# A change to a kernel

A Trainium2 kernel in Tile for eight cores. Each change is traced through the code before it is run; then its result is given, and at the end why.

## The inputs

From the reference program:

~~~python
kernel_name = 'mk_macaron_d2_jaxref_r8_201f1c'
~~~

The reference program's inputs, by name, type and shape, before any split over the cores:

~~~text
L0_attn_hidden_states: bfloat16 [4, 512, 256]
L0_attn_Wq: bfloat16 [256, 1024]
L0_attn_Wk: bfloat16 [256, 1024]
L0_attn_Wv: bfloat16 [256, 256]
L0_attn_Wg: bfloat16 [256, 256]
L0_attn_Wgk0: bfloat16 [256, 16]
L0_attn_Wgk1: bfloat16 [16, 1024]
L0_attn_bgk1: bfloat16 [1024]
L0_attn_g_norm_w: bfloat16 [32]
L0_attn_Wo: bfloat16 [256, 256]
L0_ffn_gate_weight: bfloat16 [64, 256]
L0_ffn_Wg: bfloat16 [64, 176, 256]
L0_ffn_Wu: bfloat16 [64, 176, 256]
L0_ffn_Wd: bfloat16 [64, 256, 176]
L0_ffn_Sg: bfloat16 [352, 256]
L0_ffn_Su: bfloat16 [352, 256]
L0_ffn_Sd: bfloat16 [256, 352]
L1_attn_W_q: bfloat16 [256, 2048]
L1_attn_W_kv_down: bfloat16 [256, 64]
L1_attn_W_kv_up: bfloat16 [64, 2048]
L1_attn_W_o: bfloat16 [2048, 256]
L1_ffn_Wr: bfloat16 [256, 8]
L1_ffn_We: bfloat16 [8, 256, 256]
L1_ffn_be: bfloat16 [8, 256]
~~~

## The kernel

This version passes the check below. Parts that the changes do not touch are left out, as marked.

~~~python
import concourse.bass as bass
from concourse import mybir
BF = mybir.dt.bfloat16
F32 = mybir.dt.float32
I32 = mybir.dt.int32
F16 = mybir.dt.float16
FR = mybir.dt.float32r
AF = mybir.ActivationFunctionType
ALU = mybir.AluOpType
AX = mybir.AxisListType
G8 = [list(range(8))]
A8 = ("core_a", "core_b", "hbm")
STAGE = 99
def input_shard_spec():
    return {
        "L0_attn_hidden_states": (("core_a", "core_b"), "hbm", None),
        "L0_ffn_Wg": (A8, None, None),
        "L0_ffn_Wu": (A8, None, None),
        "L0_ffn_Wd": (A8, None, None),
        "L1_attn_W_q": (None, A8),
        "L1_attn_W_kv_up": (None, A8),
        "L1_attn_W_o": (A8, None),
    }
class K:
    def __init__(self, tc, ins, outs, wp, sp, pp, dp):
        self.tc, self.nc, self.ins, self.outs = tc, tc.nc, ins, outs
        self.wp, self.sp, self.pp, self.dp = wp, sp, pp, dp
        self.pid = tc.nc.partition_id()
    def ps(self, shape, dt=F32, tag="ps", bufs=None):
        kw = {} if bufs is None else {"bufs": bufs}
        return self.pp.tile(shape, dt, tag=tag, name=tag, **kw)
    def w(self, shape, dt, name):
        return self.wp.tile(shape, dt, name=name, tag=name)
    def t(self, shape, dt, name, bufs=None, tag=None):
        kw = {} if bufs is None else {"bufs": bufs}
        return self.sp.tile(shape, dt, name=name, tag=tag or name, **kw)
    def consts0(self):
        nc = self.nc
        g = nc.gpsimd
        self.identf = self.w([128, 128], F32, "identf")
        g.memset(self.identf[:], 1.0)
        g.affine_select(out=self.identf[:], in_=self.identf[:], pattern=[[-1, 128]], compare_op=ALU.is_equal,
                        fill=0.0, base=0, channel_multiplier=1)
        self.eps = self.w([128, 1], F32, "eps")
        g.memset(self.eps[:], 1e-5)
        self.mhalf = self.w([128, 16], F32, "mhalf")
        g.memset(self.mhalf[:], -0.5)
        self.ident = self.w([128, 128], BF, "ident")
        nc.scalar.copy(self.ident[:], self.identf[:])
    def consts(self):
        nc = self.nc
        g = nc.gpsimd
        def tri(name, pattern_step, cm, base, dt=BF):
            t = self.w([128, 128], dt, name)
            g.memset(t[:], 1.0)
            g.affine_select(out=t[:], in_=t[:], pattern=[[pattern_step, 128]], compare_op=ALU.is_ge, fill=0.0,
                            base=base, channel_multiplier=cm)
            return t
        self.Uin = tri("Uin", 1, -1, 0)
# ... lines 60 to 71 left out
        self.Sio = self.w([128, 96], F32, "Sio")
        g.iota(self.Sio[:], pattern=[[1, 96]], base=0, channel_multiplier=0, allow_small_or_imprecise_dtypes=True)
        self.pio = self.w([128, 1], F32, "pio")
        g.iota(self.pio[:], pattern=[[0, 1]], base=0, channel_multiplier=1, allow_small_or_imprecise_dtypes=True)
        self.is95 = self.w([128, 1], F32, "is95")
        g.tensor_scalar(self.is95[:], self.pio[:], 95.0, None, op0=ALU.is_equal)
        self.tokb = self.w([128, 1], F32, "tokb")
        ti = self.w([128, 8], F32, "ti")
        g.iota(ti[:], pattern=[[-2048, 8]], base=0, channel_multiplier=128, allow_small_or_imprecise_dtypes=True)
        g.tensor_tensor(ti[:], ti[:], self.blk[:], op=ALU.mult)
        for h in (4, 2):
            g.tensor_tensor(ti[:, 0:h], ti[:, 0:h], ti[:, h:2 * h], op=ALU.add)
        g.tensor_tensor(self.tokb[:], ti[:, 0:1], ti[:, 1:2], op=ALU.add)
    def consts2(self):
        nc = self.nc
        g = nc.gpsimd
        self.ident16 = self.w([128, 128], F16, "ident16")
        g.tensor_copy(self.ident16[:], self.identf[:])
        self.onesf = self.w([128, 256], F32, "onesf")
        g.memset(self.onesf[:], 1.0)
# ... lines 92 to 97 left out
        self.ebase = self.w([128, 64], F32, "ebase")
        g.iota(self.ebase[:], pattern=[[96, 64]], base=0, channel_multiplier=0, allow_small_or_imprecise_dtypes=True)
        f15 = self.w([128, 15], F32, "f15")
        g.memset(f15[:], 0.0)
        g.memset(f15[:, 0:7], 1.0)
        self.before = self.w([128, 8], F32, "before")
# ... lines 104 to 115 left out
        self.UG = self.w([128, 128], FR, "UG")
        g.tensor_scalar(self.UG[:], ug[:], mid[:], None, op0=ALU.subtract)
        self.zero = self.w([128, 128], FR, "zero")
        g.tensor_scalar(self.zero[:], ug[:], 0.0, None, op0=ALU.mult)
        self.midb = self.w([128, 2], FR, "midb")
        g.tensor_copy(self.midb[:], mid[:].broadcast_to([128, 2]))
# ... lines 122 to 144 left out
    def gate_sync(self, src):
        self.ngate = getattr(self, "ngate", 0) + 1
        d = self.dp.tile([1, src.shape[-1]], src.dtype, name="gate%d" % self.ngate, tag="gate%d" % self.ngate)
        return self.nc.sync.dma_start(out=d[:], in_=src).ins
    def loads1(self):
        nc, I = self.nc, self.ins
        q = nc.sync
        q.dma_start(out=self.sgu[:, 0], in_=I["L0_ffn_Sg"][:].rearrange("(m p) h -> p m h", p=88))
        q.dma_start(out=self.sgu[:, 1], in_=I["L0_ffn_Su"][:].rearrange("(m p) h -> p m h", p=88))
        q.dma_start(out=self.sd, in_=I["L0_ffn_Sd"][:].rearrange("(p j) m -> p j m", j=2))
    def loads_fold(self):
        nc, I = self.nc, self.ins
        self.mWq = self.ldw("L1_attn_W_q", 256)
        self.mWup = self.w([64, 256], BF, "mWup")
        nc.sync.dma_start(out=self.mWup[:], in_=I["L1_attn_W_kv_up"][:])
        self.mWo = self.ldw("L1_attn_W_o", 256)
    def ldw(self, name, n, dt=BF):
        t = self.w([128, 2, n], dt, "w_" + name)
        (self.nc.sync if dt == BF else self.nc.gpsimd).dma_start(
            out=t[:], in_=self.ins[name][:].rearrange("(j p) n -> p j n", p=128))
        return t
    def loads_gla(self, *after):
# ... lines 167 to 172 left out
        V, A = nc.vector.tensor_copy, nc.scalar.copy
        jobs, o = [], 0
        for key, n in (("Wgk0", 16), ("Wgk1", 1024), ("Wv", 256), ("Wg", 256), ("Wo", 256)):
            src = I["L0_attn_" + key]
            if key == "Wgk1":
# ... lines 178 to 181 left out
                o += n
            else:
                t = self.w([128, 2, n], FR, "w_L0_attn_" + key)
                sv = stb[:, o:o + 2 * n].rearrange("p (j n) -> p j n", j=2)
# ... lines 186 to 198 left out
    def late_loads(self):
        with self.tc.issue_after(self.gate_sync(self.x[0:1, 1])):
            self.loads_l1()
    def loads_l1(self):
# ... lines 203 to 208 left out
        q.dma_start(out=self.be[:], in_=I["L1_ffn_be"][:])
        self.We = self.w([128, 8, 2, 256], BF, "We")
        q.dma_start(out=self.We[:], in_=I["L1_ffn_We"][:].rearrange("e (j p) f -> p e j f", p=128))
        g = nc.gpsimd.tensor_copy(self.w([1, 8], F32, "lg_")[:], self.x[0:1, 1, 0:8])
        with self.tc.issue_after(g.ins):
            self.mWkd = ld("L1_attn_W_kv_down", 64, FR)
    def prep_gate(self):
        nc = self.nc
        p = self.ps([128, 2, 64], BF)
        for j in range(2):
            nc.tensor.transpose(p[:, j], self.gw[:, j * 128:(j + 1) * 128], self.ident[:64, :64])
        self.gwT = self.w([128, 2, 64], F32, "gwT")
        nc.scalar.copy(self.gwT[:], p[:])
    def prep_gu(self):
        nc = self.nc
        self.wguT = self.w([128, 8, 2, 2, 2, 88], BF, "wguT")
        for e in range(8):
            p = self.ps([128, 2, 2, 2, 88], BF)
            for gi, src in ((0, self.wg), (1, self.wu)):
                for j in range(2):
                    for mt in range(2):
                        nc.tensor.transpose(p[:, gi, j, mt], src[:, e, mt, j * 128:(j + 1) * 128],
                                            self.ident[:88, :88])
            nc.scalar.copy(self.wguT[:, e], p[:])
    def prep_d(self, es):
        nc = self.nc
        if es[0] == 0:
            self.wdT = self.w([88, 8, 2, 256], BF, "wdT")
        for e in es:
            p2 = self.ps([88, 2, 2, 128], BF)
            for mt in range(2):
                for j in range(2):
                    nc.tensor.transpose(p2[:, mt, j], self.wd[:, e, j, mt * 88:(mt + 1) * 88], self.ident[:])
            nc.scalar.copy(self.wdT[:, e].rearrange("p m (h j) -> p m j h", j=2), p2[:])
    def prep_shared(self):
        nc = self.nc
        self.sguT = self.w([128, 2, 2, 4, 88], BF, "sguT")
        for gi in range(2):
            p = self.ps([128, 2, 4, 88], BF)
            for j in range(2):
                for mt in range(4):
                    nc.tensor.transpose(p[:, j, mt], self.sgu[:, gi, mt, j * 128:(j + 1) * 128], self.ident[:88, :88])
            nc.scalar.copy(self.sguT[:, gi], p[:])
        self.sdT = self.w([88, 4, 256], BF, "sdT")
        p = self.ps([88, 4, 2, 128], BF)
        for mt in range(4):
            for j in range(2):
                nc.tensor.transpose(p[:, mt, j], self.sd[:, j, mt * 88:(mt + 1) * 88], self.ident[:])
        nc.scalar.copy(self.sdT[:].rearrange("p m (h j) -> p m j h", j=2), p[:])
    def prep_mha(self, *after):
# ... lines 259 to 261 left out
        for h in range(2):
            for j in range(2):
                nc.tensor.transpose(p[:, h, j], self.mWq[:, j, h * 128:(h + 1) * 128], self.ident[:])
        nc.any.tensor_copy(WqT[:].rearrange("p h d -> p (h d)"), p[:].rearrange("p h j d -> p (h j d)"))
        WuT = self.w([128, 2, 64], BF, "WuT")
        p = self.ps([128, 2, 64], BF)
        for h in range(2):
            nc.tensor.transpose(p[:, h], self.mWup[:, h * 128:(h + 1) * 128], self.ident[:64, :64])
        nc.any.tensor_copy(WuT[:], p[:])
        fold = self.w([128, 256], FR, "fold")
        fold2 = self.w([128, 256], F16, "fold2")
        p = self.ps([128, 2, 2, 64])
        for j in range(2):
            for h in range(2):
                nc.tensor.matmul(p[:, j, h], lhsT=WqT[:, h, j * 128:(j + 1) * 128], rhs=WuT[:, h], start=True, stop=True)
        nc.any.tensor_copy(fold[:], p[:].rearrange("p j h l -> p (j h l)"))
        p = self.ps([128, 256])
        for h in range(2):
            nc.tensor.matmul(p[h * 64:(h + 1) * 64, :], lhsT=WuT[:, h], rhs=self.mWo[:, h], start=True, stop=True)
        nc.any.tensor_copy(fold2[:], p[:])
        self.myfold, self.myfold2 = fold, fold2
    def share_folds(self):
        self.fold = self.w([128, 8, 256], FR, "foldall")
        self.allgather(self.fold, self.myfold, "f1")
        self.fold2 = self.w([128, 8, 256], F16, "foldall2")
        self.allgather(self.fold2, self.myfold2, "f2")
    def allgather(self, every, mine, stream):
        tc = self.tc
        with tc.collective(replica_groups=G8, shared_outs=[every[:]], sems=1, stream=stream) as cc:
            (s,) = cc.sems
            cc.remote_dma_broadcast_einops(every[:], mine[:], remote_sem=s, repeat="R p f -> S p R f")
            cc.wait_inc(s, 16, acquire=[every[:]])
    def mm(self, out, pairs):
        for i, (l, r) in enumerate(pairs):
            ins = self.nc.tensor.matmul(out, lhsT=l, rhs=r, start=(i == 0), stop=(i == len(pairs) - 1))
        return ins
    def rpow(self, out, var, eps, n):
        ve = self.t([128, n], F32, "ve%d" % n, bufs=2)
        self.nc.vector.tensor_scalar(ve[:], var, eps, None, op0=ALU.add)
        self.nc.gpsimd.tensor_tensor(out, ve[:], self.mhalf[:, :n], op=ALU.pow)
    def ract(self, out, var, eps, n, scale=1.0):
        S = self.nc.scalar
        ve = self.t([128, n], F32, "va%d" % n, bufs=2)
        S.activation(ve[:], var, AF.Ln, bias=self.eps[:], scale=scale)
        S.activation(out, ve[:], AF.Exp, scale=-0.5)
    def layernorm(self, dt, src=None, act=True):
        nc, x = self.nc, self.x if src is None else src
        st = self.t([128, 2, 6], F32, "bnst")
        mv = self.t([128, 2, 2], F32, "bnmv")
        rs = self.t([128, 2], F32, "rstd")
        xn = self.t([128, 2, 256], dt, "xnf")
        for n in range(2):
            nc.vector.bn_stats(st[:, n], x[:, n])
            nc.vector.bn_aggr(mv[:, n], st[:, n])
            (self.ract if act else self.rpow)(rs[:, n:n + 1], mv[:, n, 1:2], 1e-5, 1)
            nc.vector.tensor_scalar(xn[:, n], x[:, n], mv[:, n, 0:1], rs[:, n:n + 1], op0=ALU.subtract, op1=ALU.mult)
        return xn
    def transpose_f32(self, xn, dt=BF):
        nc = self.nc
        p = self.ps([128, 2, 256])
        for n in range(2):
            for j in range(2):
                nc.tensor.transpose(p[:, j, n * 128:(n + 1) * 128], xn[:, n, j * 128:(j + 1) * 128], self.identf[:])
        xT32 = self.t([128, 2, 256], F32, "xT32")
        nc.scalar.copy(xT32[:], p[:])
        xT = self.t([128, 2, 256], dt, "xT")
        nc.vector.tensor_copy(xT[:], p[:])
        return xT32, xT
    def transpose_fr(self, xn, name="xTr"):
        nc = self.nc
        xT = self.t([128, 2, 256], FR, name, tag="xT32")
        for n in range(2):
            p = self.ps([128, 2, 128])
            for j in range(2):
                nc.tensor.transpose(p[:, j], xn[:, n, j * 128:(j + 1) * 128], self.identf[:])
            (nc.vector.tensor_copy if n == 0 else nc.scalar.copy)(xT[:, :, n * 128:(n + 1) * 128], p[:])
        return xT
    def table(self, name, after):
        with self.tc.issue_after(after.ins):
            self.nc.scalar.preload_act_table_set(name)
    def moe(self, layer):
        nc, tc, x = self.nc, self.tc, self.x
        V, S, P = nc.vector, nc.scalar, nc.gpsimd
        hp = layer == 0
        DT = F32 if hp else F16
        HT = BF if hp else F16
        xn = self.layernorm(F32, self.xb if hp else None, act=not hp)
        if hp:
            xnb = xn
        else:
            xnb = self.t([128, 2, 256], F16, "xnb")
            S.copy(xnb[:], xn[:])
# ... lines 354 to 365 left out
        for n in range(2):
            pT = self.ps([128, 2, 128])
            for j in range(2):
                nc.tensor.transpose(pT[:, j], xn[:, n, j * 128:(j + 1) * 128], self.identf[:])
            (V.tensor_copy if n == 0 else S.copy)(xT32[:, :, n * 128:(n + 1) * 128], pT[:])
        for n in range(2):
            for j in range(2):
# ... lines 373 to 384 left out
        for n in range(2):
            V.tensor_scalar(mask[:, n], tmp[:, n], v8[:, n, 5:6], None, op0=ALU.is_ge)
        mall = self.t([128, 8, 128], BF, "mall%d" % layer, tag="mall" if layer else "on")
        with tc.collective(replica_groups=G8, shared_outs=[mall[:]], sems=1, stream="m%d" % layer) as cc:
            (sm_,) = cc.sems
            cc.remote_dma_broadcast_einops(mall[:], mask[:].rearrange("p n e -> p (n e)"), remote_sem=sm_,
# ... lines 391 to 393 left out
        with tc.issue_after(mp.ins):
            dx = self.dp.tile([2048, 256], DT, name="dx%d" % layer, tag="dx%d" % layer)
            with tc.collective(replica_groups=G8, shared_outs=[dx[:]], sems=1, stream="x%d" % layer) as ccx:
                (smx,) = ccx.sems
                ccx.remote_dma_broadcast_einops(dx[:].rearrange("(r n p) d -> p r n d", r=8, p=128), xnb[:],
                                                remote_sem=smx, repeat="R p n d -> S p R n d")
                ccx.wait_inc(smx, 16, acquire=[dx[:]])
        nmx = self.t([128, 2], F32, "nmx")
        V.tensor_scalar(nmx[:], v8[:, :, 0], -1.0, None, op0=ALU.mult)
        ex = self.t([128, 2, 72], F32, "ex")
        sm = self.t([128, 2], F32, "sm")
# ... lines 405 to 418 left out
        M = self.t([128, 8, 16], BF, "M")
        V.tensor_copy(M[:], mall[:].rearrange("p r (n e) -> p (r n) e", n=2)[:, :, bass.ds(self.pid * 8, 8)]
                      .rearrange("p i e -> p e i"))
        pc = self.ps([128, 128])
        nc.tensor.matmul(pc[:], lhsT=M[:].rearrange("p e i -> p (e i)"), rhs=self.Uin[:], start=True, stop=True)
        R = self.t([128, 131], BF, "R")
        V.tensor_copy(R[:, 0:128], pc[:])
# ... lines 426 to 447 left out
        for g0, ne in ((0, 2), (2, 3), (5, 3)):
# ... lines 449 to 461 left out
            for k in range(ne):
                cmp = self.t([96, 128], BF, "cmp", bufs=2)
                V.tensor_scalar(cmp[:], pg[:, k, 0:128], r[:, k:k + 1], 0.0, op0=ALU.is_le, op1=ALU.add,
                                accum_out=jj[:, k:k + 1])
            lastv = V.tensor_tensor(idx[:, g0:g0 + ne], gx[:, :ne, 2], jj[:, :ne], op=ALU.add)
            for e in range(g0, g0 + ne):
                lastg = P.indirect_dma_start(buf[:, e], None, dx[:], bass.IndirectOffsetOnAxis(ap=idx[:, e:e + 1], axis=0))
        if hp:
            self.prep_d([0, 1, 2, 3])
        do = self.dp.tile([6144, 256], DT, name="do%d" % layer, tag="do%d" % layer)
        dov = do[:].rearrange("(r e s) h -> s r e h", r=8, s=96)
        ob = self.t([96, 8, 256], DT, "ob", tag="T4")
        idm = self.identf if hp else self.ident16
        bTs, aTs = {}, {}
        def ex_t(e):
            pt = self.ps([128, 2, 96], DT)
            for j in range(2):
                nc.tensor.transpose(pt[:, j], buf[:, e, j * 128:(j + 1) * 128], idm[:96, :96])
            bT = self.t([128, 2, 96], HT, "bT", bufs=3)
            bTs[e] = [bT]
            if hp:
                (V.tensor_copy if e < 2 else S.copy)(bT[:], pt[:])
                bTl = self.t([128, 2, 96], BF, "bTl", bufs=3)
                V.tensor_tensor(bTl[:], pt[:], bT[:], op=ALU.subtract)
                bTs[e].append(bTl)
            else:
                V.tensor_copy(bT[:], pt[:])
        def ex_gu(e):
            p = self.ps([88, 2, 2, 96])
            for gi in range(2):
                for mt in range(2):
                    self.mm(p[:, gi, mt], [(self.wguT[:, e, gi, j, mt], bp[:, j]) for j in range(2) for bp in bTs[e]])
            sg = self.t([88, 2, 96], F32, "sg", bufs=2)
            S.activation(sg[:], p[:, 0], AF.Silu)
            a = self.t([88, 2, 96], HT, "a", bufs=3)
            aTs[e] = [a]
            if hp:
                a32 = self.t([88, 2, 96], F32, "a32", bufs=2)
                V.tensor_tensor(a32[:], sg[:], p[:, 1], op=ALU.mult)
                S.copy(a[:], a32[:])
                al = self.t([88, 2, 96], BF, "al", bufs=3)
                V.tensor_tensor(al[:], a32[:], a[:], op=ALU.subtract)
                aTs[e].append(al)
            else:
                V.tensor_tensor(a[:], sg[:], p[:, 1], op=ALU.mult)
        with tc.collective(replica_groups=G8, shared_outs=[do[:]], sems=1, stream="o%d" % layer) as cc:
            (sm_,) = cc.sems
            def ex_d(e):
                p = self.ps([96, 256])
                lp = self.mm(p[:], [(ap[:, mt], self.wdT[:, e, mt]) for mt in range(2) for ap in aTs[e]])
                ls = S.copy(ob[:, e], p[:])
                if e in (0, 2, 4, 6, 7):
                    f = e - 1 if e in (2, 4, 6) else e
                    cc.remote_dma_broadcast_einops(dov[:, :, f:e + 1], ob[:, f:e + 1], remote_sem=sm_,
                                                   repeat="R s e h -> S s R e h", exact_deps=True)
                return lp, ls
            with tc.manual_schedule(engines={mybir.EngineType.PE}):
                for i in range(8 + 2):
                    if i < 8:
                        ex_t(i)
                    if hp and 2 <= i < 6:
                        self.prep_d([i + 2])
                    if 1 <= i < 9:
# ... lines 525 to 527 left out
            with tc.issue_after(lastv.ins):
# ... lines 529 to 535 left out
                for r in range(8):
                    for n in range(2):
                        nc.tensor.matmul(pp_[:], lhsT=self.ones[:], rhs=mw[:, r, n * 64:(n + 1) * 64].unsqueeze(1).broadcast_to([128, 2, 64]),
                                         start=(r == 0 and n == 0), stop=False)
                nc.tensor.matmul(pp_[:, 1], lhsT=self.ones[:], rhs=mask[:, 0], start=False, stop=False, skip_group_check=True)
                nc.tensor.matmul(pp_[:], lhsT=self.Ust[:], rhs=mask[:], start=False, stop=True)
                sl = self.t([128, 2, 64], F32, "sl")
                V.scalar_tensor_tensor(sl[:], pp_[:], 95.0, self.ebase[:].unsqueeze(1).broadcast_to([128, 2, 64]), op0=ALU.min, op1=ALU.add)
# ... lines 544 to 552 left out
            with tc.issue_after(lastp.ins), tc.issue_after(lasts.ins):
# ... lines 554 to 558 left out
                if hp:
                    V.tensor_tensor(xTl[:], xT32[:], xT[:], op=ALU.subtract)
                xparts = [xT, xTl] if hp else [xT]
                aS = self.t([88, 4, 256], HT, "aS", tag="gate")
                aSl = self.t([88, 4, 256], BF, "aSl", tag="v")
                for mt in range(4):
                    p = self.ps([88, 2, 256])
                    for gi in range(2):
                        self.mm(p[:, gi], [(self.sguT[:, gi, j, mt], xp[:, j]) for j in range(2) for xp in xparts])
                    sg = self.t([88, 256], F32, "sgS", bufs=2)
                    self.lastsilu = S.activation(sg[:], p[:, 0], AF.Silu)
                    if hp:
                        a32 = self.t([88, 256], F32, "aS32", bufs=2)
                        V.tensor_tensor(a32[:], sg[:], p[:, 1], op=ALU.mult)
                        S.copy(aS[:, mt], a32[:])
                        V.tensor_tensor(aSl[:, mt], a32[:], aS[:, mt], op=ALU.subtract)
                    else:
                        V.tensor_tensor(aS[:, mt], sg[:], p[:, 1], op=ALU.mult)
                pS = self.ps([128, 2, 256])
                for n in range(2):
                    self.mm(pS[:, n], [(ap[:, mt, n * 128:(n + 1) * 128], self.sdT[:, mt])
                                       for mt in range(4) for ap in ([aS, aSl] if hp else [aS])])
                V.scalar_tensor_tensor(x[:], pS[:], 0.5, self.xb[:] if hp else x[:], op0=ALU.mult, op1=ALU.add)
            cc.wait_inc(sm_, 80, acquire=[do[:]])
        if hp:
            g = self.gate_sync(do[0:1, 0:64])
            with tc.issue_after(g):
                self.loads_gla()
            with tc.issue_after(lasts.ins), tc.issue_after(lastp.ins):
                self.prep_mha()
        self.table("natural_log_exp_and_others", self.lastsilu)
        yk = self.t([128, 12, 256], DT, "yk", tag="T2")
        for n in range(2):
            for k in range(6):
                P.indirect_dma_start(yk[:, n * 6 + k], None, do[:], bass.IndirectOffsetOnAxis(ap=ik[:, n, k:k + 1], axis=0))
                V.scalar_tensor_tensor(x[:, n], yk[:, n * 6 + k], wk[:, n, k:k + 1], x[:, n], op0=ALU.mult, op1=ALU.add)
    def gla(self):
        nc, tc, x = self.nc, self.tc, self.x
        V, S, P = nc.vector, nc.scalar, nc.gpsimd
        xn = self.layernorm(F32)
        xT = self.transpose_fr(xn)
        pz = self.ps([16, 256])
        for j in range(2):
            nc.tensor.matmul(pz[:], lhsT=self.Wgk0[:, j], rhs=xT[:, j], start=(j == 0), stop=(j == 1))
        z1 = self.t([17, 256], FR, "z1")
        P.tensor_copy(z1[:], self.onesf[0:17, :])
        lz = V.tensor_copy(z1[0:16, :], pz[:])
        lzp = P.tensor_copy(self.t([1, 8], F32, "lzp")[:], z1[0:1, 0:8].bitcast(F32))
        with tc.issue_after(lzp.ins):
            self.share_folds()
        gd = self.t([128, 2, 1024], FR, "gd", tag="T3")
        qq = self.t([128, 8, 256], FR, "qq", tag="T5")
        kk = self.t([128, 8, 256], FR, "kk", tag="T4")
        v = self.t([128, 2, 256], FR, "v")
        e12 = self.t([128, 8, 2, 2], F32, "e12")
        kt = self.t([128, 2, 8, 128], FR, "kt", tag="T6")
        send = self.t([128, 256], F32, "send")
        s1 = self.t([128, 8, 32], F32, "s1")
        s2 = self.t([128, 8, 32], F32, "s2")
        S1m = self.t([128, 8, 32], F32, "S1m")
        cf = self.t([128, 4, 8], F32, "cf")
        gate = self.t([128, 2, 256], F32, "gate")
        gth = self.t([128, 2, 256], F32, "gth", tag="sq")
        AT = self.t([128, 2, 8, 128], FR, "AT", tag="T7")
        def bc(ap):
            return ap.unsqueeze(2).broadcast_to([128, 8, 32])
        def proj(dst, w, h2, scale, eng):
            p = self.ps([128, 2, 256])
            for hh in range(2):
                h = h2 * 2 + hh
                for j in range(2):
                    nc.tensor.matmul(p[:, hh], lhsT=w[:, j, h * 128:(h + 1) * 128], rhs=xT[:, j], start=(j == 0), stop=(j == 1))
            if scale is None:
                eng.tensor_copy(dst[:, h2 * 2:h2 * 2 + 2], p[:])
            else:
                eng.tensor_scalar(dst[:, h2 * 2:h2 * 2 + 2], p[:], scale, None, op0=ALU.mult)
        def own(w):
            p = self.ps([128, 2, 256])
            for n in range(2):
                for j in range(2):
                    nc.tensor.matmul(p[:, n], lhsT=xT[:, j, n * 128:(n + 1) * 128], rhs=w[:, j], start=(j == 0), stop=(j == 1))
            return p
        ENs, EPs = {}, {}
        def gcum(h2):
            pG = self.ps([128, 2, 2, 128])
            for hh in range(2):
                for n in range(2):
                    h = h2 * 2 + hh
                    nc.tensor.matmul(pG[:, hh, n], lhsT=gd[:, n, h * 128:(h + 1) * 128], rhs=self.UG[:], start=True, stop=True)
            EN = self.t([128, 2, 256], F32, "EN", bufs=3, tag="ab")
            S.activation(EN[:].rearrange("p h t -> p (h t)"), pG[:].rearrange("p h n t -> p (h n t)"), AF.Exp, scale=-1.0)
            V.tensor_tensor(kk[:, h2 * 2:h2 * 2 + 2], kk[:, h2 * 2:h2 * 2 + 2], EN[:], op=ALU.mult)
            EPs[h2] = pG
        def gpos(h2):
            EP = self.t([128, 2, 256], F32, "EP", bufs=2, tag="PT")
            S.activation(EP[:].rearrange("p h t -> p (h t)"), EPs[h2][:].rearrange("p h n t -> p (h n t)"), AF.Exp)
            V.tensor_copy(e12[:, h2 * 2:h2 * 2 + 2, :, 1], EP[:].rearrange("p h (n t) -> p h n t", n=2)[:, :, :, 127])
            (P if h2 % 2 == 0 else V).tensor_tensor(qq[:, h2 * 2:h2 * 2 + 2], qq[:, h2 * 2:h2 * 2 + 2], EP[:], op=ALU.mult)
        def gmid(h2):
            for h in (2 * h2, 2 * h2 + 1):
                for n in range(2):
                    nc.tensor.matmul(pm[:, h, n], lhsT=gd[:, n, h * 128:(h + 1) * 128], rhs=self.midb[:], start=True, stop=True)
        def ktr(h2):
            p = self.ps([128, 2, 2, 128])
            for n in range(2):
                for hh in range(2):
                    nc.tensor.transpose(p[:, n, hh], kk[:, h2 * 2 + hh, n * 128:(n + 1) * 128].bitcast(F32), self.identf[:])
            S.copy(kt[:, :, h2 * 2:h2 * 2 + 2], p[:])
        with tc.manual_schedule(engines={mybir.EngineType.PE}):
            for c in range(2):
                for n in range(2):
                    p = self.ps([128, 512])
                    nc.tensor.matmul(p[:], lhsT=z1[:, n * 128:(n + 1) * 128], rhs=self.Wgk1[:, c * 512:(c + 1) * 512], start=True, stop=True)
                    ab = self.t([128, 512], F32, "ab", bufs=3)
                    S.activation(ab[:], p[:], AF.Abs)
                    S.activation(ab[:], ab[:], AF.Exp, scale=-1.0)
                    S.activation(ab[:], ab[:], AF.Ln, bias=1.0)
                    V.scalar_tensor_tensor(gd[:, n, c * 512:(c + 1) * 512], p[:], 0.0, ab[:], op0=ALU.min, op1=ALU.subtract)
            for h2 in range(4):
                proj(kk, self.Wk, h2, None, V)
            V.tensor_copy(v[:], own(self.Wv)[:])
            for h2 in range(4):
                proj(qq, self.Wq, h2, 128.0 ** -0.5, V)
            for h2 in range(4):
                gcum(h2)
                if h2 == 1:
                    pm = self.ps([128, 8, 2, 2])
                if h2 >= 1:
                    gmid(h2 - 1)
            for h2 in range(4):
                ktr(h2)
                if h2 == 1:
                    gmid(3)
                    S.activation(e12[:, :, :, 0], pm[:, :, :, 0], AF.Exp)
                gpos(h2)
            V.tensor_tensor(cf[:, 0], e12[:, :, 0, 1], e12[:, :, 1, 0], op=ALU.mult)
            V.tensor_tensor(cf[:, 1], cf[:, 0], e12[:, :, 1, 1], op=ALU.mult)
            V.tensor_scalar(cf[:, 2], e12[:, :, 0, 0], self.odd[:], None, op0=ALU.mult)
            V.tensor_tensor(cf[:, 3], cf[:, 2], cf[:, 0], op=ALU.mult)
            pu = self.ps([128, 2, 8, 32])
            for n in range(2):
                for h in range(8):
                    nc.tensor.matmul(pu[:, n, h], lhsT=kt[:, n, h], rhs=v[:, n, h * 32:(h + 1) * 32], start=True, stop=True)
            V.tensor_tensor(s1[:], pu[:, 0], bc(cf[:, 1]), op=ALU.mult)
            V.tensor_tensor(s2[:], pu[:, 1], bc(e12[:, :, 1, 1]), op=ALU.mult)
            V.tensor_tensor(send[:].rearrange("p (h d) -> p h d", h=8), s1[:], s2[:], op=ALU.add)
            sall = self.t([128, 8, 256], F32, "sall", tag="coll")
            self.allgather(sall, send, "st")
            V.tensor_tensor(S1m[:], pu[:, 0], bc(cf[:, 0]), op=ALU.mult)
            p = own(self.Wg)
            V.tensor_copy(gate[:], p[:])
            V.tensor_scalar(gth[:], p[:], -80.0, None, op0=ALU.max)
            S.activation(gth[:], gth[:], AF.Exp, scale=-1.0)
            S.activation(gth[:], gth[:], AF.Ln, bias=1.0)
            S.activation(gth[:], gth[:], AF.Exp, scale=-1.0)
            po = self.ps([128, 2, 8, 32])
            nc.tensor.matmul(po[:].rearrange("p n h d -> p (n h d)"), lhsT=self.zero[:], rhs=gd[:, 0, 0:512], start=True, stop=True)
            for n in range(2):
                for h4 in range(2):
                    p = self.ps([128, 4, 128])
                    for hh in range(4):
                        h = h4 * 4 + hh
                        nc.tensor.matmul(p[:, hh], lhsT=kk[:, h, n * 128:(n + 1) * 128], rhs=qq[:, h, n * 128:(n + 1) * 128], start=True, stop=True)
                    V.tensor_tensor(AT[:, n, h4 * 4:h4 * 4 + 4], p[:], self.Uin[:].unsqueeze(1).broadcast_to([128, 4, 128]), op=ALU.mult)
            for n in range(2):
                for h in range(8):
                    nc.tensor.matmul(po[:, n, h], lhsT=AT[:, n, h], rhs=v[:, n, h * 32:(h + 1) * 32], start=False, stop=True, skip_group_check=True)
            V.tensor_tensor(gate[:], gate[:], gth[:], op=ALU.mult)
            V.tensor_tensor(gate[:].rearrange("p n (h d) -> p (n h) d", d=32), gate[:].rearrange("p n (h d) -> p (n h) d", d=32),
                            self.gnw[:].unsqueeze(1).broadcast_to([128, 16, 32]), op=ALU.mult)
            st = self.t([128, 2, 8, 32], FR, "st")
            ta = self.t([128, 8, 32], F32, "ta")
            sv = sall[:].rearrange("p (b o) (h d) -> p b o h d", o=2, h=8)[:, bass.ds(self.pid // 2, 1), 0].rearrange("p b h d -> p (b h) d")
            V.tensor_tensor(st[:, 0], sv, bc(cf[:, 2]), op=ALU.mult)
            V.tensor_tensor(ta[:], sv, bc(cf[:, 3]), op=ALU.mult)
            V.tensor_tensor(st[:, 1], ta[:], S1m[:], op=ALU.add)
            sq = self.t([128, 2, 8, 32], F32, "sq")
            on = self.t([128, 2, 8, 32], F32, "on")
            ms = self.t([128, 2, 8], F32, "ms")
            rr = self.t([128, 2, 8], F32, "rr")
            ob = self.t([128, 2, 256], F32, "og", tag="xnf")
            oT = self.t([128, 2, 256], FR, "oT", tag="xT32")
            for n in range(2):
                for h in range(8):
                    nc.tensor.matmul(po[:, n, h], lhsT=qq[:, h, n * 128:(n + 1) * 128], rhs=st[:, n, h], start=False, stop=True,
                                     skip_group_check=True)
            for n in range(2):
                S.activation(sq[:, n].rearrange("p h d -> p (h d)"), po[:, n].rearrange("p h d -> p (h d)"), AF.Square)
                V.tensor_tensor(on[:, n].rearrange("p h d -> p (h d)"), po[:, n].rearrange("p h d -> p (h d)"), gate[:, n], op=ALU.mult)
            for n in range(2):
                V.tensor_reduce(ms[:, n], sq[:, n], axis=AX.X, op=ALU.add)
                self.ract(rr[:, n], ms[:, n], 1e-5, 8, scale=1.0 / 32)
            for n in range(2):
                V.tensor_tensor(ob[:, n].rearrange("p (h d) -> p h d", h=8), on[:, n], bc(rr[:, n]), op=ALU.mult)
                p = self.ps([128, 2, 128])
                for j in range(2):
                    nc.tensor.transpose(p[:, j], ob[:, n, j * 128:(j + 1) * 128], self.identf[:])
                (V.tensor_copy if n == 0 else S.copy)(oT[:, :, n * 128:(n + 1) * 128], p[:])
            for n in range(2):
                p = self.ps([128, 256])
# ... lines 759 to 761 left out
    def ffn1(self, last=False):
        nc, tc, x = self.nc, self.tc, self.x
        V, S, P = nc.vector, nc.scalar, nc.gpsimd
# ... lines 765 to 788 left out
        for n in range(2):
            nc.tensor.transpose(pt[:, n * 128:(n + 1) * 128], gt[:, n], self.identf[:])
        gT = self.t([8, 256], F16, "gT")
        S.copy(gT[:], pt[:])
        pa = self.ps([128, 2, 256])
        zs = self.t([128, 2, 4, 256], F16, "zs", tag="T6")
        for n in range(2):
            for e2 in range(4):
                p = self.ps([128, 2, 256])
                for i in range(2):
                    for j in range(2):
                        nc.tensor.matmul(p[:, i], lhsT=xT[:, j, n * 128:(n + 1) * 128], rhs=self.We[:, e2 * 2 + i, j], start=(j == 0), stop=(j == 1))
                V.scalar_tensor_tensor(x[:, n], p[:, 0], gt[:, n, e2 * 2:e2 * 2 + 1], x[:, n], op0=ALU.mult, op1=ALU.add)
                S.activation(zs[:, n, e2], p[:, 1], AF.Copy, scale=gt[:, n, e2 * 2 + 1:e2 * 2 + 2])
        for n in range(2):
            nc.tensor.matmul(pa[:, n], lhsT=gT[:, n * 128:(n + 1) * 128], rhs=self.be[:], start=True, stop=False)
            for e2 in range(4):
                nc.tensor.matmul(pa[:, n], lhsT=self.ident16[:], rhs=zs[:, n, e2], start=False, stop=(e2 == 3))
            V.tensor_tensor(x[:, n], x[:, n], pa[:, n], op=ALU.add)
    def mha(self):
        nc, tc, x = self.nc, self.tc, self.x
        V, S, P = nc.vector, nc.scalar, nc.gpsimd
# ... lines 811 to 826 left out
        for k in range(4):
            nc.tensor.transpose(p[:, k], kT[0:64, k // 2, (k % 2) * 128:(k % 2) * 128 + 128].bitcast(F32), self.identf[:64, :64])
        V.tensor_copy(va[:, :, 0:64], p[:])
        qa = self.t([65, 16, 256], FR, "qa", tag="T1")
        for r in range(8):
            p = self.ps([64, 2, 256])
            for hh in range(2):
                for j in range(2):
                    nc.tensor.matmul(p[:, hh], lhsT=self.fold[:, r, j * 128 + hh * 64:j * 128 + hh * 64 + 64], rhs=xT[:, j], start=(j == 0), stop=(j == 1))
            (S.copy if r % 2 else V.tensor_copy)(qa[0:64, 2 * r:2 * r + 2], p[:])
        sc = 128.0 ** -0.5
        on = self.t([128, 2, 16, 64], F16, "on16", tag="T7")
# ... lines 839 to 841 left out
        def pass1(h):
            if h % 2 == 0:
                mxs[h // 2] = self.t([128, 2, 2], F32, "mx", bufs=2)
            mx = mxs[h // 2]
            for n in range(2):
                p = self.ps([128, 512])
                nc.tensor.matmul(p[:], lhsT=qa[0:64, h, n * 128:(n + 1) * 128], rhs=kf, start=True, stop=True)
                V.tensor_reduce(mx[:, h % 2, n:n + 1], p[:], axis=AX.X, op=ALU.max, negate=True)
        def maxrow(g):
            pt = self.ps([4, 128])
            nc.tensor.transpose(pt[:], mxs[g][:].rearrange("p h n -> p (h n)"), self.identf[:])
            mT = self.t([4, 128], FR, "mT", bufs=2)
            S.copy(mT[:], pt[:])
            nc.sync.dma_start(out=qa[64:65, g * 2:g * 2 + 2].bitcast(F32).rearrange("o h (n t) -> o (h n) t", n=2), in_=mT[:].bitcast(F32))
        def pass2(h):
            PTs[h] = self.t([128, 4, 256], F16, "PT", bufs=2)
            for k2 in range(2):
                p = self.ps([128, 2, 256])
                for k in range(2):
                    nc.tensor.matmul(p[:, k], lhsT=kT[:, k2, k * 128:(k + 1) * 128], rhs=qa[:, h], start=True, stop=True)
                S.activation(PTs[h][:, k2 * 2:k2 * 2 + 2], p[:], AF.Exp, scale=sc)
        def av(h):
            if h % 2 == 0:
                pos[h // 2] = self.ps([128, 2, 2, 65])
            po = pos[h // 2]
            for n in range(2):
                for k in range(4):
                    nc.tensor.matmul(po[:, n, h % 2], lhsT=PTs[h][:, k, n * 128:(n + 1) * 128], rhs=va[:, k], start=(k == 0), stop=(k == 3))
            if h % 2 == 1:
                rc = self.t([128, 2, 2], F32, "rc", bufs=2)
                V.reciprocal(rc[:], po[:, :, :, 64])
                V.tensor_tensor(on[:, :, h - 1:h + 1], po[:, :, :, 0:64], rc[:].unsqueeze(3).broadcast_to([128, 2, 2, 64]), op=ALU.mult)
        def otr(r):
            p = self.ps([128, 2, 128], F16)
            for n in range(2):
                nc.tensor.transpose(p[:, n], on[:, n, r * 2:r * 2 + 2].rearrange("p h l -> p (h l)"), self.ident16[:])
            S.copy(oT[:, r], p[:].rearrange("p n t -> p (n t)"))
        L = 5
        hot = self.ps([128, 512])
        with tc.manual_schedule(engines={mybir.EngineType.PE}):
            for s in range(16 + L + 4):
                for w in (512, 512) if s < L + 1 else (256,):
                    nc.tensor.matmul(hot[:, 0:w], lhsT=self.ident[:], rhs=self.We[:, 0].rearrange("p j f -> p (j f)")[:, 0:w], start=True, stop=True)
                if s < 16:
                    pass1(s)
                if s >= 2 and s % 2 == 0 and s <= 16:
                    maxrow(s // 2 - 1)
                if 0 <= s - L < 16:
                    pass2(s - L)
                if 0 <= s - L - 1 < 16:
                    av(s - L - 1)
                h = s - L - 3
                if h >= 1 and h % 2 == 1 and h < 16:
                    otr(h // 2)
        p = self.ps([128, 2, 256])
        for n in range(2):
            for r in range(8):
                nc.tensor.matmul(p[:, n], lhsT=oT[:, r, n * 128:(n + 1) * 128], rhs=self.fold2[:, r], start=(r == 0), stop=(r == 7))
            V.tensor_tensor(x[:, n], x[:, n], p[:, n], op=ALU.add)
    def finish(self):
        nc = self.nc
        xo = self.t([128, 512], BF, "xo", tag="xTl")
        nc.vector.tensor_copy(xo[:], self.x[:].rearrange("p n d -> p (n d)"))
        xa = self.t([128, 8, 512], BF, "xa", tag="coll")
        self.allgather(xa, xo, "out")
        o = self.outs[0][:].rearrange("b (h n p) d -> p (b h) n d", h=2, p=128)
        xv = xa[:].rearrange("p r (n d) -> p r n d", n=2)
        nc.sync.dma_start(out=o[:, 0:4], in_=xv[:, 0:4])
        nc.scalar.dma_start(out=o[:, 4:8], in_=xv[:, 4:8])
def kernel(tc, ins, outs):
    nc = tc.nc
    with (
        tc.sbuf_pool(name="wp", bufs=1) as wp,
        tc.sbuf_pool(name="sp", bufs=1) as sp,
        tc.psum_pool(name="pp", bufs=8) as pp,
        tc.tile_pool(name="dp", bufs=1, space=bass.MemoryType.DRAM) as dp,
    ):
        k = K(tc, ins, outs, wp, sp, pp, dp)
        k.loads0()
        k.consts0()
        for i, f in enumerate([lambda: k.moe(0), lambda: (k.late_loads(), k.gla()), lambda: k.moe(1), k.ffn1, k.mha, k.ffn1]):
            if i < STAGE:
                f()
        k.finish()
~~~

## The check

Each version is built for the chip and then run in the instruction-level simulator with its race detector on. The run must end, and the outputs must be finite and agree with the reference within bounds. A version can fail by a data race, a semaphore race, a deadlock, NaN or inf, wrong values, a read of memory that it has not written, or a refusal by the build. The simulator fills memory that was never written with NaN and refuses most reads of bytes that still belong to an earlier tile. Tile gives a tile its slot at its first write; tiles of one tag take their slots in the order in which the code first writes them, while other ready work may be reordered; a deadlock over slots is found when the kernel is built.

## Change 1, to the kernel above

~~~diff
--- before.py
+++ after.py
@@ -26,6 +26,7 @@
         self.tc, self.nc, self.ins, self.outs = tc, tc.nc, ins, outs
         self.wp, self.sp, self.pp, self.dp = wp, sp, pp, dp
         self.pid = tc.nc.partition_id()
+        self.hot = self.ps([128, 512], tag="hot", bufs=1)
     def ps(self, shape, dt=F32, tag="ps", bufs=None):
         kw = {} if bufs is None else {"bufs": bufs}
         return self.pp.tile(shape, dt, tag=tag, name=tag, **kw)
@@ -291,6 +292,10 @@
             (s,) = cc.sems
             cc.remote_dma_broadcast_einops(every[:], mine[:], remote_sem=s, repeat="R p f -> S p R f")
             cc.wait_inc(s, 16, acquire=[every[:]])
+    def warm(self, k, rhs=None):
+        for _ in range(k):
+            self.nc.tensor.matmul(self.hot[:], lhsT=self.ident[:], rhs=self.wguT[:, 0].rearrange("p g j m c -> p (g j m c)")[:, 0:512] if rhs is None else rhs,
+                                  start=True, stop=True)
     def mm(self, out, pairs):
         for i, (l, r) in enumerate(pairs):
             ins = self.nc.tensor.matmul(out, lhsT=l, rhs=r, start=(i == 0), stop=(i == len(pairs) - 1))
@@ -591,6 +596,11 @@
         for n in range(2):
             for k in range(6):
                 P.indirect_dma_start(yk[:, n * 6 + k], None, do[:], bass.IndirectOffsetOnAxis(ap=ik[:, n, k:k + 1], axis=0))
+                if DT == F32:
+                    nc.tensor.matmul(self.hot[:, 0:256], lhsT=self.identf[:], rhs=yk[:, n * 6 + k], start=True, stop=True)
+                else:
+                    for _ in range(4):
+                        nc.tensor.matmul(self.hot[:, 0:256], lhsT=self.ident16[:], rhs=yk[:, n * 6 + k], start=True, stop=True)
                 V.scalar_tensor_tensor(x[:, n], yk[:, n * 6 + k], wk[:, n, k:k + 1], x[:, n], op0=ALU.mult, op1=ALU.add)
     def gla(self):
         nc, tc, x = self.nc, self.tc, self.x
@@ -699,6 +709,8 @@
             for n in range(2):
                 for h in range(8):
                     nc.tensor.matmul(pu[:, n, h], lhsT=kt[:, n, h], rhs=v[:, n, h * 32:(h + 1) * 32], start=True, stop=True)
+                    if h % 4 == 3 and n == 0:
+                        self.warm(2)
             V.tensor_tensor(s1[:], pu[:, 0], bc(cf[:, 1]), op=ALU.mult)
             V.tensor_tensor(s2[:], pu[:, 1], bc(e12[:, :, 1, 1]), op=ALU.mult)
             V.tensor_tensor(send[:].rearrange("p (h d) -> p h d", h=8), s1[:], s2[:], op=ALU.add)
@@ -711,6 +723,7 @@
             S.activation(gth[:], gth[:], AF.Exp, scale=-1.0)
             S.activation(gth[:], gth[:], AF.Ln, bias=1.0)
             S.activation(gth[:], gth[:], AF.Exp, scale=-1.0)
+            self.warm(2)
             po = self.ps([128, 2, 8, 32])
             nc.tensor.matmul(po[:].rearrange("p n h d -> p (n h d)"), lhsT=self.zero[:], rhs=gd[:, 0, 0:512], start=True, stop=True)
             for n in range(2):
@@ -723,6 +736,9 @@
             for n in range(2):
                 for h in range(8):
                     nc.tensor.matmul(po[:, n, h], lhsT=AT[:, n, h], rhs=v[:, n, h * 32:(h + 1) * 32], start=False, stop=True, skip_group_check=True)
+                    if h % 4 == 3:
+                        self.warm(1)
+            self.warm(6)
             V.tensor_tensor(gate[:], gate[:], gth[:], op=ALU.mult)
             V.tensor_tensor(gate[:].rearrange("p n (h d) -> p (n h) d", d=32), gate[:].rearrange("p n (h d) -> p (n h) d", d=32),
                             self.gnw[:].unsqueeze(1).broadcast_to([128, 16, 32]), op=ALU.mult)
@@ -877,11 +893,10 @@
                 nc.tensor.transpose(p[:, n], on[:, n, r * 2:r * 2 + 2].rearrange("p h l -> p (h l)"), self.ident16[:])
             S.copy(oT[:, r], p[:].rearrange("p n t -> p (n t)"))
         L = 5
-        hot = self.ps([128, 512])
         with tc.manual_schedule(engines={mybir.EngineType.PE}):
             for s in range(16 + L + 4):
                 for w in (512, 512) if s < L + 1 else (256,):
-                    nc.tensor.matmul(hot[:, 0:w], lhsT=self.ident[:], rhs=self.We[:, 0].rearrange("p j f -> p (j f)")[:, 0:w], start=True, stop=True)
+                    nc.tensor.matmul(self.hot[:, 0:w], lhsT=self.ident[:], rhs=self.We[:, 0].rearrange("p j f -> p (j f)")[:, 0:w], start=True, stop=True)
                 if s < 16:
                     pass1(s)
                 if s >= 2 and s % 2 == 0 and s <= 16:
@@ -913,7 +928,7 @@
     with (
         tc.sbuf_pool(name="wp", bufs=1) as wp,
         tc.sbuf_pool(name="sp", bufs=1) as sp,
-        tc.psum_pool(name="pp", bufs=8) as pp,
+        tc.psum_pool(name="pp", bufs=7) as pp,
         tc.tile_pool(name="dp", bufs=1, space=bass.MemoryType.DRAM) as dp,
     ):
         k = K(tc, ins, outs, wp, sp, pp, dp)
~~~

### Trace

**Step 1. The hunks in order.**
- `__init__`: `self.hot = self.ps([128, 512], tag="hot", bufs=1)`, a new PSUM tag.
- `warm(k, rhs=None)`: k matmuls into `self.hot[:]`, with `ident` and the first 512 columns of `wguT[:, 0]`.
- `moe` tail: after each gather into `yk`, one F32 matmul (layer 0) or four F16 matmuls (layer 1) into `self.hot[:, 0:256]`.
- `gla`: `warm(2)` at n=0, h=3 and 7 inside the `pu` loop; `warm(2)` before `po`; `warm(1)` at h=3 and 7 for both n in the AT·v loop; then `warm(6)`.
- `mha`: the local `hot` tile goes, and its matmuls write `self.hot`.
- `kernel`: PSUM pool `bufs` 8 → 7.

**Step 2. Can `__init__` make the tile, and does PSUM hold it?**
`self.wp, self.sp, self.pp, self.dp = wp, sp, pp, dp` stands above the new line, and `ps` reads only `self.pp`. The tile is 512 × 4 = 2048 bytes, one bank. Tag `ps` now has 7 slots and `hot` has 1, which makes 8 banks. The earlier version gave all 8 banks to `ps`, so no unseen second tag could have had a bank. The Trainium skill's page on PSUM gives 8 banks of 2 KiB per partition, so the sum fits exactly.

**Step 3. Do 7 slots of `ps` suffice in `gla`, where PE order is fixed?**
First writes run in this order: pG0, pG1, pm, pG2, pG3, kt0, kt1, kt2, kt3, pu.
- kt0 is the sixth live tile and kt1 the seventh, if nothing has been released.
- `gmid(3)` writes the existing `pm` after kt1, so it needs no slot.
- kt2 is the eighth. It can take kt0's slot after `S.copy(kt[:, :, h2 * 2:h2 * 2 + 2], p[:])`, or pG0's after the EP activation of `gpos(0)`. Neither reader waits on kt2.
- EP has two slots. EP2 waits for the readers of EP0, which are a V copy and the `qq` multiply on P; these need only EP0 and the already projected `qq`.
- EN has three slots under tag `ab`; EN3 waits for the `kk` multiply of EN0, which needs only the projected `kk`.

There is no cycle here.

Later in the block `pu` lives until `S1m`, `po` lives until its `Square` and the multiply by `gate`, and each other `p` has one or two prompt readers. At most about four are live at once.

**Step 4. The other places with 7 slots.**
In `moe` the expert loop opens one tile each in `ex_t`, `ex_gu`, `ex_d` and `prep_d`, each read by V or S with no later PE input. For a middle trip, i=4, that is the tiles of `ex_t(4)`, `prep_d([6])`, and the gu and d stages of earlier experts; four at a time with prompt readers. `pp_`, `pS` and the shared-expert `p` follow.

In `ffn1`, `pa` is named before the loop but first written after it. Tile gives a slot at first write, so it holds nothing while the eight loop tiles turn over.

In the `mha` loop the old `hot` took one of 8, leaving 7 for the rest; now the rest has 7 again. That count is unchanged. The heads of `moe` and `mha` are partly left out, so their live tiles cannot be counted there.

**Step 5. Who writes `wguT` before `warm` reads it?**
`prep_gu` builds it: for each e, `p[:, gi, j, mt]` is filled for all eight (gi, j, mt) combinations and `nc.scalar.copy(self.wguT[:, e], p[:])` copies the whole. The call to `prep_gu` is in lines left out, but `ex_gu` of `moe(0)` reads `self.wguT[:, e, gi, j, mt]`, and `moe(0)` is traced before `gla`. The tile is in `wp` under its own tag, so nothing reuses its bytes.

Shape: `wguT[:, 0]` is [128, 2, 2, 2, 88]; the pattern `p g j m c` names five dims, giving 704 columns, and 0:512 lies inside. Both operands are BF; the output is 512 F32 columns, the one-bank limit.

**Step 6. The `yk` matmuls.**
For layer 0, `DT` is F32, so `identf` [128, 128] F32 meets `yk[:, 0]` [128, 256] F32. Both are plain F32, as in the transposes with `identf`, and the output is 256 F32 columns of one bank. For layer 1, `DT` is F16: `ident16` and `yk` are both F16. `ident16` is already used in `ex_t` of layer 1 through `idm`, so it exists by then.

Are the bytes there? The gather into `yk[:, n * 6 + k]` stands directly above, and Tile adds a wait for its DMA. Trips (0,0), (0,5) and (1,5) use slices 0, 5 and 11 of 12. The V operation after it also only reads `yk`, so no conflict arises between PE and V. The next T2 tile must additionally wait for these matmuls, which wait only on gathers already issued; no later T2 writer feeds them.

**Step 7. Could the filler disturb an accumulation group?**
The AT·v loop adds into `po` with `start=False`, relying on bits set by the `self.zero` matmul. `warm(1)` comes after h=3 and h=7 with `start=True`. The Trainium skill's PSUM page confines that clear to the 2 KiB bank containing the output. `hot` and `po` are separate live tiles in separate banks, so the bits of `po` survive; the `qq`·`st` matmuls that follow add correctly. The `pu` matmuls each start and stop alone, and are in another bank as well.

**Step 8. Races on `hot`.**
Only TensorE writes it, and nothing reads it. The same skill page says matmuls start and complete in program order; the row-tile exception does not apply, since every filler uses all 128 rows. Successive overwrites are therefore ordered. An unread PSUM tile was already present in `mha` in the old form.

**Step 9. The `mha` hunk.**
`self.hot[:, 0:w]` with w = 512 or 256 takes the old operands. No other printed line uses the removed local name: `pass1`, `maxrow`, `pass2`, `av` and `otr` allocate their own tiles. `self.ident` and `self.We` are BF as before. No wait that the data needs disappears with the removed allocation.

**Step 10. Weighing.**
No fault was found. No value that reaches the output is altered: every added instruction writes only `hot`. The riskiest access is the F32 read of `yk` by PE, closed by the `P.indirect_dma_start(yk[:, n * 6 + k], ...)` line above it with Tile's dependency. The remaining risk is slot pressure with 7 banks, where the `gla` order peaks at 7 and frees through independent readers, and unseen heads of phases. The forecast is that it passes.

Verdict before the run: it passes the check (chance of passing: 89 in 100).

### Result

The version passed the check.

## Why change 1 passed

A near version produced NaN or inf:

~~~text
concourse.bass_interp.WorkerFailure: Worker process crashed during simulation: 1 (exit code 1), 3 (exit code 1), 6 (exit code 1), 7 (exit code 1)
Worker 1 raised bass_rust.NonfiniteError: yk_1048 has 127 nan elements, 0.19378662109375%
(The other workers' errors are in this exception's `raised`, and on stderr.)
~~~

From that version to this one:

~~~diff
--- before.py
+++ after.py
@@ -598,5 +598,5 @@
                 P.indirect_dma_start(yk[:, n * 6 + k], None, do[:], bass.IndirectOffsetOnAxis(ap=ik[:, n, k:k + 1], axis=0))
                 if DT == F32:
-                    self.warm(2, yk[:, n * 6 + k].bitcast(BF))
+                    nc.tensor.matmul(self.hot[:, 0:256], lhsT=self.identf[:], rhs=yk[:, n * 6 + k], start=True, stop=True)
                 else:
                     for _ in range(4):
~~~

The easiest place to break was the layer 0 filler on the gathered rows. `yk` has dtype `DT`, which is `F32` when `hp`, and the filler reads `yk[:, n * 6 + k]` at that dtype against `self.identf[:]`, also F32. Each gathered value enters TensorE as the finite float it is, and the result lands only in `hot`.

The near version read the same bytes through `.bitcast(BF)`. Half of those 16-bit words are the low halves of F32 values, which are arbitrary mantissa bits; where the eight bits in the exponent's place are all ones, a BF16 reader sees NaN or inf. The message fits: `yk_1048 has 127 nan elements, 0.19378662109375%`. That share is 127 of 65536 elements, and 128 × 512 BF16 columns is one bitcast slice. Random low halves would be nonfinite about once in 256, or 0.39% of them, hence about 0.2% of all words. The message names `yk` and not `hot`, and its count fits only the bitcast view, so with the diff it gives the deciding rule: the simulator checks a matmul operand at the dtype it is read in, even when the output is discarded.

The bank count holds too: 7 `ps` slots and 1 `hot` slot fill the 8 banks, so the `start=True` fillers cannot clear the bits of `po`.

On a chip. No chip run of this version is shown, and a pass in the simulator leaves that open.

The trace in hindsight. The forecast was right. Step 6 decided it: "Both are plain F32" is exactly where the near version differs, though the step did not name reinterpreted bits as the danger. Step 3's first-write list (pG0, pG1, pm, pG2, pG3, kt0 to kt3, pu) recounts correctly, with kt1 seventh and kt2 eighth. Step 5's 704 columns and step 2's 2048 bytes recount too. Step 3's "At most about four are live at once" is an estimate and not a bound: with V behind, `pu`, the `Wg` tile, `po` and the four `AT` tiles can be open together, which is seven and still fits the 7 slots.

The result settles the slot doubt of steps 4 and 10, including the partly printed heads of `moe` and `mha`. Step 5 rested on the unseen call to `prep_gu`, inferred from the reads in `ex_gu`; the run confirms that `wguT` was readable there.

To carry over. When filler matmuls are added on live data, check the dtype in which each operand is read: a bitcast of F32 bytes to BF16 can present NaN to the simulator's operand check even if nothing reads the product. Also count the banks that the filler's own tile takes from the pool.
